# A change to a kernel

A Trainium2 kernel in Tile for eight cores. Each change is traced through the code before it is run; then its result is given, and at the end why.

## The inputs

From the reference program:

~~~python
kernel_name = 'mk_sandwich_d1_jaxref_r4_2120cc'
_drawn_inputs = setup_float32
def setup_float32(seed: int=0):
    np.random.seed(seed)
    _w = jnp.asarray
    def _L0_attn_setup():
        import jax, jax.numpy as jnp
        import numpy as np
        DIM = 512
        HIDDEN = 1024
        BATCH = 4
        SEQ = 512
        key = jax.random.key(0)
        ks = jax.random.split(key, 4)
        scale_in = 1.0 / np.sqrt(DIM)
        scale_out = 1.0 / np.sqrt(HIDDEN)
        return {'x': jax.random.normal(ks[0], (BATCH, SEQ, DIM), dtype=jnp.float32), 'W_in': jax.random.normal(ks[1], (HIDDEN, DIM), dtype=jnp.float32) * scale_in, 'b_in': jnp.zeros((HIDDEN,), dtype=jnp.float32), 'W_out': jax.random.normal(ks[2], (DIM, HIDDEN), dtype=jnp.float32) * scale_out, 'b_out': jnp.zeros((DIM,), dtype=jnp.float32), 'gamma': jnp.ones((HIDDEN,), dtype=jnp.float32), 'beta': jnp.zeros((HIDDEN,), dtype=jnp.float32)}
    _L0_attn_in = _L0_attn_setup()
    def _L0_ffn_setup():
        import jax, jax.numpy as jnp
        import numpy as np
        B, S, H, I = (1, 64, 512, 1536)
        def _quantized_matmul(x, w, scale):
            wq = w.astype(jnp.float8_e4m3fn).astype(x.dtype)
            y = jnp.einsum('bsi,io->bso', x, wq)
            return y * scale
        key = jax.random.key(0)
        ks = jax.random.split(key, 7)
        return {'x': jax.random.normal(ks[0], (B, S, H), dtype=jnp.float32), 'gate_w': jax.random.normal(ks[1], (H, I), dtype=jnp.float32) * 0.02, 'up_w': jax.random.normal(ks[2], (H, I), dtype=jnp.float32) * 0.02, 'down_w': jax.random.normal(ks[3], (I, H), dtype=jnp.float32) * 0.02, 'gate_scale': jax.random.uniform(ks[4], (I,), dtype=jnp.float32, minval=0.5, maxval=1.5), 'up_scale': jax.random.uniform(ks[5], (I,), dtype=jnp.float32, minval=0.5, maxval=1.5), 'down_scale': jax.random.uniform(ks[6], (H,), dtype=jnp.float32, minval=0.5, maxval=1.5)}
    _L0_ffn_in = _L0_ffn_setup()
    _d = {'L0_attn_x': _L0_attn_in['x'], 'L0_attn_W_in': _L0_attn_in['W_in'], 'L0_attn_b_in': _L0_attn_in['b_in'], 'L0_attn_W_out': _L0_attn_in['W_out'], 'L0_attn_b_out': _L0_attn_in['b_out'], 'L0_attn_gamma': _L0_attn_in['gamma'], 'L0_attn_beta': _L0_attn_in['beta'], 'L0_ffn_gate_w': _L0_ffn_in['gate_w'], 'L0_ffn_up_w': _L0_ffn_in['up_w'], 'L0_ffn_down_w': _L0_ffn_in['down_w'], 'L0_ffn_gate_scale': _L0_ffn_in['gate_scale'], 'L0_ffn_up_scale': _L0_ffn_in['up_scale'], 'L0_ffn_down_scale': _L0_ffn_in['down_scale']}
    _x0 = _d['L0_attn_x']
    _d['L0_attn_x'] = jax.random.normal(jax.random.fold_in(jax.random.key(0), 1), (2, 1024, 512), dtype=_x0.dtype)
    del _x0
    return _d
def setup_float32(seed=0):
    import zlib
    import numpy as np
    out = dict(_drawn_inputs(seed))
    spreads = {'L0_attn_b_in': (0.0, 0.1),
     'L0_attn_b_out': (0.0, 0.1),
     'L0_attn_gamma': (1.0, 0.2),
     'L0_attn_beta': (0.0, 0.1)}
    factors = {}
    for name, (base, spread) in spreads.items():
        noise = np.random.default_rng([zlib.crc32(name.encode()), seed]).standard_normal(out[name].shape)
        drawn = base * np.exp(spread * noise) if base else spread * noise
        out[name] = jnp.asarray(drawn.astype(out[name].dtype))
    for name, factor in factors.items():
        out[name] = (out[name] * factor).astype(out[name].dtype)
    return out
def setup_inputs():
    return {k: jnp.asarray(v).astype(jnp.bfloat16) for k, v in setup_float32(0).items()}
~~~

## The kernel

This version passes the check below.

~~~python
import numpy as np
import concourse.bass as bass
from concourse import mybir
from concourse.kernels.custom_comms.operand import get_peer_info
from concourse.libnrt import PhysicalAddress, logical_to_physical_core_id
from concourse.masks import make_identity
BF = mybir.dt.bfloat16
F32 = mybir.dt.float32
I32 = mybir.dt.int32
U16 = mybir.dt.uint16
ACT = mybir.ActivationFunctionType
OP = mybir.AluOpType
L = 8
H = L // 2
WARM = 64
TOK = 256
MEET = 5
HALO = WARM + L
HC = HALO // L
T = HALO + TOK
C = TOK // L
CC = C + 1
TC = HC + C
NS = 4
EPS = 1e-5
NQ = 1536
WORDER = (("d", 0), ("g", 0), ("g", 1), ("d", 1), ("g", 2), ("g", 3), ("d", 2), ("u", 0), ("u", 1), ("d", 3), ("u", 2), ("u", 3))
def input_shard_spec():
    return {}
def kernel(tc, ins, outs):
    nc = tc.nc
    x, out = ins["L0_attn_x"], outs[0]
    xf = x[:, :, :].rearrange("b s d -> (b s) d")
    w_in, w_out = ins["L0_attn_W_in"], ins["L0_attn_W_out"]
    pid_sp = nc.sync.partition_id()
    mask_np = np.ones((8, 128), np.float32)
    mask_np[0] = 0.0
    mask_np[4] = 0.0
    mask_dram = nc.inline_tensor(mask_np)
    with tc.tile_pool(name="const", bufs=1) as cp, tc.tile_pool(name="work", bufs=2) as wp, \
            tc.tile_pool(name="psz", bufs=6, space=bass.MemoryType.PSUM) as ppz, \
            tc.tile_pool(name="psb", bufs=2, space=bass.MemoryType.PSUM) as ppb, \
            tc.manual_schedule():
        def psz(shape, dt, nm):
            return ppz.tile(shape, dt, name=nm, tag="z")
        def psb(shape, dt, nm):
            return ppb.tile(shape, dt, name=nm, tag="b")
        win = [cp.tile([128, 2, 512], BF, name=f"win{i}") for i in range(4)]
        w_in_v = w_in[:, :].rearrange("(g p) d -> p g d", p=128)
        xt = [cp.tile([128, 512], BF, name=f"xt{i}") for i in range(2)]
        xh = cp.tile([HALO, 512], BF, name="xh")
        def half_rows(v, h):
            return v.rearrange("(c h e) d -> h c e d", h=2, e=H)[h]
        for i in range(2):
            nc.scalar.dma_start(out=win[i][:], in_=w_in_v[:, 2 * i:2 * i + 2, :])
        nc.sync.dma_start(out=xt[0][:], in_=half_rows(xf[bass.ds(pid_sp * TOK, TOK), :], 0))
        nc.sync.dma_start(out=xt[1][:], in_=half_rows(xf[bass.ds(pid_sp * TOK, TOK), :], 1))
        hoff = (pid_sp * TOK + (2048 - HALO)) % 2048
        nc.sync.dma_start(out=xh[:], in_=xf[bass.ds(hoff, HALO), :])
        for i in range(2, 4):
            nc.sync.dma_start(out=win[i][:], in_=w_in_v[:, 2 * i:2 * i + 2, :])
        mask = cp.tile([128, 1], F32, name="mask")
        nc.sync.dma_start(out=mask[:], in_=mask_dram[bass.ds(pid_sp, 1), :].rearrange("o p -> p o"))
        wout = cp.tile([128, 4, 1024], BF, name="wout")
        for i in range(2):
            nc.sync.dma_start(out=wout[:, 2 * i:2 * i + 2, :],
                              in_=w_out[256 * i:256 * i + 256, :].rearrange("(k p) h -> p k h", p=128))
        bout = cp.tile([1, 512], BF, name="bout")
        nc.sync.dma_start(out=bout[:], in_=ins["L0_attn_b_out"][:].rearrange("(o d) -> o d", o=1))
        gw = ins["L0_ffn_gate_w"][:, :].rearrange("(k p) i -> p k i", p=128)
        uw = ins["L0_ffn_up_w"][:, :].rearrange("(k p) i -> p k i", p=128)
        dw = ins["L0_ffn_down_w"][:, :].rearrange("(k p) h -> p k h", p=128)
        raw = {}
        dsc = cp.tile([128, 512], BF, name="dsc")
        for nm, k in WORDER:
            t = cp.tile([128, NQ], BF, name=f"raw{nm}{k}")
            if nm == "d":
                nc.sync.dma_start(out=t[:].rearrange("p (a h) -> p a h", a=3), in_=dw[:, 3 * k:3 * k + 3, :])
            else:
                nc.sync.dma_start(out=t[:], in_=(gw if nm == "g" else uw)[:, k, :])
            raw[nm, k] = t
        nc.sync.dma_start(out=dsc[:], in_=ins["L0_ffn_down_scale"][:].rearrange("(o d) -> o d", o=1).broadcast_to([128, 512]))
        ident = cp.tile([128, 128], BF, name="ident")
        make_identity(nc, ident[:])
        vec = cp.tile([48, 128], BF, name="vec")
        for nm, r0, n in (("L0_attn_gamma", 0, 8), ("L0_attn_b_in", 8, 8), ("L0_attn_beta", 16, 8),
                          ("L0_ffn_gate_scale", 24, 12), ("L0_ffn_up_scale", 36, 12)):
            nc.gpsimd.dma_start(out=vec[r0:r0 + n, :], in_=ins[nm][:].rearrange("(g p) -> g p", p=128))
        zero = cp.tile([128, 512], BF, name="zero")
        nc.vector.memset(zero[:], 0.0)
        stall = cp.tile([128, 9, 9], F32, name="stall")
        nc.vector.memset(stall[:], 0.0)
        nc.vector.memset(stall[:, :, 8:9], 512 * EPS)
        mvall = cp.tile([128, 9, 2], F32, name="mvall")
        rsall = cp.tile([128, 9], F32, name="rsall")
        mhalf = cp.tile([128, 1], F32, name="mhalf")
        nc.vector.memset(mhalf[:], -0.5)
        ones = cp.tile([1, 128], BF, name="ones")
        nc.vector.memset(ones[:], 1.0)
        onef = cp.tile([128, 1], F32, name="onef")
        nc.vector.memset(onef[:], 1.0)
        init = cp.tile([128, 2, CC], BF, name="init")
        nc.gpsimd.memset(init[:], 0.0)
        def spin(n, cols=512):
            wu = psz([128, 512], F32, "wu")
            for _ in range(n):
                nc.tensor.matmul(wu[:, :cols], lhsT=zero[:, :128], rhs=zero[:, :cols], start=True, stop=True)
        def stats(src, parts, n):
            nc.vector.bn_stats(out=stall[:parts, n, 0:6], in_=src)
            nc.vector.bn_aggr(out=mvall[:parts, n, :], in_=stall[:parts, n, :])
            nc.gpsimd.tensor_tensor(out=rsall[:parts, n:n + 1], in0=mvall[:parts, n, 1:2], in1=mhalf[:parts, :], op=OP.pow)
        def center(out, src, parts, n):
            nc.vector.tensor_scalar(out=out, in0=src, scalar1=mvall[:parts, n, 0:1], scalar2=rsall[:parts, n:n + 1],
                                    op0=OP.subtract, op1=OP.mult)
        winT = cp.tile([128, 8, 4, 128], BF, name="winT")
        def win_t(g, eng, ps=psb):
            pt = ps([128, 4, 128], BF, "pt")
            for k in range(4):
                nc.tensor.transpose(pt[:, k, :], win[g // 2][:, g % 2, k * 128:(k + 1) * 128], ident[:])
            (nc.vector.tensor_copy if eng is nc.vector else nc.scalar.copy)(winT[:, g, :, :], pt[:])
        xT = cp.tile([128, 4, T], BF, name="xT")
        xTm = xT[:, :, HALO:].rearrange("p k (c h e) -> p k h c e", h=2, e=H)
        def x_t(n, eng, ps=psb):
            parts = srcs[n][1]
            pt = ps([128, 4, 128], BF, "ptx")
            for k in range(4):
                nc.tensor.transpose(pt[:, k, :parts], xns[n][:parts, k * 128:(k + 1) * 128], ident[:parts, :parts])
            copy = nc.vector.tensor_copy if eng is nc.vector else nc.scalar.copy
            if n < 2:
                copy(xTm[:, :, n, :, :], pt[:].rearrange("p k (c e) -> p k c e", e=H))
            else:
                copy(xT[:, :, :HALO], pt[:, :, :HALO])
        srcs = ((xt[0], 128), (xt[1], 128), (xh, HALO))
        xns = [wp.tile([128, 512], BF, name=f"xn{n}") for n in range(3)]
        def bn(n):
            src, parts = srcs[n]
            nc.vector.bn_stats(out=stall[:parts, n, 0:6], in_=src[:, :])
        def agg(n):
            parts = srcs[n][1]
            nc.vector.bn_aggr(out=mvall[:parts, n, :], in_=stall[:parts, n, :])
            nc.gpsimd.tensor_tensor(out=rsall[:parts, n:n + 1], in0=mvall[:parts, n, 1:2], in1=mhalf[:parts, :], op=OP.pow)
        def norm(n):
            src, parts = srcs[n]
            center(xns[n][:parts, :], src[:, :], parts, n)
        spin(5)
        win_t(0, nc.scalar)
        win_t(1, nc.scalar)
        win_t(2, nc.scalar)
        win_t(3, nc.scalar)
        bn(0)
        agg(0)
        bn(2)
        agg(2)
        norm(0)
        bn(1)
        agg(1)
        norm(2)
        norm(1)
        spin(4)
        pv = psb([128, 48], BF, "pv")
        nc.tensor.transpose(pv[:], vec[:], ident[:48, :48])
        vT = cp.tile([128, 48], F32, name="vT")
        nc.vector.tensor_copy(vT[:], pv[:])
        x_t(0, nc.scalar)
        win_t(4, nc.scalar, psz)
        win_t(5, nc.scalar, psz)
        bias = cp.tile([128, 8], F32, name="bias")
        nc.vector.tensor_add(bias[:], vT[:, 8:16], vT[:, 16:24])
        for j in range(2):
            nc.gpsimd.tensor_scalar(out=init[:, j, 0:1], in0=mask[:], scalar1=-1.0, scalar2=1.0, op0=OP.mult, op1=OP.mult)
            nc.gpsimd.tensor_copy(init[:, j, 1:2], mask[:])
        diag = [cp.tile([128, 2, 128], BF, name=f"diag{i}") for i in range(NS)]
        for g in range(8):
            nc.gpsimd.tensor_scalar(out=diag[g // 2][:, g % 2, :], in0=ident[:], scalar1=vT[:, g:g + 1],
                                    scalar2=1.0, op0=OP.mult, op1=OP.mult)
        U = [cp.tile([128, 2, T], BF, name=f"U{i}") for i in range(NS)]
        Uv = [u[:].rearrange("p g (c e) -> p g c e", e=L) for u in U]
        pus = {}
        def u_mm(gs, n):
            for g in gs:
                if g not in pus:
                    pus[g] = psz([128, T], F32, "pu")
                pu, u = pus[g], U[g // 2]
                out = pu[:, HALO:].rearrange("p (c h e) -> p h c e", h=2, e=H)[:, n] if n < 2 else pu[:, :HALO]
                rhs = (lambda k: xTm[:, k, n, :, :]) if n < 2 else (lambda k: xT[:, k, :HALO])
                for k in range(4):
                    nc.tensor.matmul(out, lhsT=winT[:, g, k, :], rhs=rhs(k), start=(k == 0), stop=(k == 3), skip_group_check=True)
                if n == 2:
                    nc.vector.tensor_scalar(out=u[:, g % 2, :HALO], in0=pu[:, :HALO], scalar1=bias[:, g:g + 1], scalar2=mask[:, 0:1],
                                            op0=OP.add, op1=OP.mult)
                elif n == 1:
                    if g % 2:
                        nc.vector.tensor_scalar(out=u[:, g % 2, HALO:], in0=pu[:, HALO:], scalar1=bias[:, g:g + 1], scalar2=None, op0=OP.add)
                    else:
                        nc.scalar.activation(u[:, g % 2, HALO:], pu[:, HALO:], ACT.Identity, bias=bias[:, g:g + 1])
        u_mm((0, 1), 0)
        x_t(2, nc.vector)
        u_mm((2, 3), 0)
        x_t(1, nc.vector)
        u_mm(range(4), 2)
        win_t(6, nc.scalar)
        win_t(7, nc.scalar)
        u_mm(range(4), 1)
        u_mm(range(4, 8), 2)
        u_mm(range(4, 8), 0)
        u_mm(range(4, 8), 1)
        xc = [cp.tile([128, 512], F32, name=f"xc{h}") for h in range(2)]
        vx1 = cp.tile([128, 2], F32, name="vx1")
        nc.gpsimd.tensor_scalar(out=vx1[:], in0=mvall[:, 0:2, 1], scalar1=1.0, scalar2=1.0, op0=OP.add, op1=OP.mult)
        for h in range(2):
            nc.gpsimd.tensor_scalar(out=xc[h][:], in0=xt[h][:], scalar1=mvall[:, h, 0:1], scalar2=2.0 / 512, op0=OP.subtract, op1=OP.mult)
        woT = cp.tile([128, 8, 512], BF, name="woT")
        wot = {}
        def wout_t(g, half):
            if half == 0:
                wot[g] = psb([128, 4, 128], BF, "pto")
            for k in range(2 * half, 2 * half + 2):
                nc.tensor.transpose(wot[g][:, k, :], wout[:, k, g * 128:(g + 1) * 128], ident[:])
            if half:
                nc.vector.tensor_copy(woT[:, g, :], wot[g][:].rearrange("p a b -> p (a b)"))
        def quant(nm, k):
            r = raw[nm, k]
            tag = "d" if nm == "d" else "w"
            m = wp.tile([128, NQ], BF, name="qm" + tag)
            tt = wp.tile([128, NQ], BF, name="qt" + tag)
            yield lambda: nc.vector.tensor_scalar(out=m[:].bitcast(U16), in0=r[:].bitcast(U16), scalar1=0x7F80, scalar2=None, op0=OP.bitwise_and)
            yield lambda: nc.vector.tensor_scalar(out=m[:], in0=m[:], scalar1=2.0 ** -6, scalar2=24.0, op0=OP.max, op1=OP.mult)
            if nm == "d":
                nc.gpsimd.tensor_add(tt[:], r[:], m[:])
                nc.gpsimd.tensor_sub(r[:], tt[:], m[:])
            else:
                yield lambda: nc.vector.tensor_add(tt[:], r[:], m[:])
                yield lambda: nc.vector.tensor_sub(r[:], tt[:], m[:])
        def scale_down(k):
            v = raw["d", k][:].rearrange("p (a h) -> p a h", a=3)
            nc.vector.tensor_tensor(out=v, in0=v, in1=dsc[:].unsqueeze(1).broadcast_to([128, 3, 512]), op=OP.mult)
        def dve_work():
            todo = [quant(nm, k) for nm, k in WORDER]
            active = []
            while todo or active:
                if todo and len(active) < 2:
                    active.append(todo.pop(0))
                q = active.pop(0)
                op = next(q, None)
                if op:
                    yield op
                    active.append(q)
            for k in range(4):
                yield lambda k=k: scale_down(k)
        st0 = [cp.tile([128, 2, CC], BF, name=f"st{i}") for i in range(NS)]
        S = [[cp.tile([128, 2, CC, H], BF, name=f"S{h}_{i}") for i in range(NS)] for h in range(2)]
        AHEAD = 2
        def run(steps, after=None):
            zs = {}
            def prefill(n):
                if n < len(steps):
                    i, c0, cols, e, _, _ = steps[n]
                    zs[n] = psz([128, 2, CC], F32, "z")
                    nc.tensor.matmul(zs[n][:, :, :cols], lhsT=ident[:], rhs=Uv[i][:, :, c0:c0 + cols, e], start=True, stop=False,
                                     skip_group_check=True)
            for n in range(AHEAD):
                prefill(n)
            for n, (i, c0, cols, e, src, dst) in enumerate(steps):
                z = zs.pop(n)
                for j in range(2):
                    nc.tensor.matmul(z[:, j, :cols], lhsT=diag[i][:, j, :], rhs=src(j), start=False, stop=True, skip_group_check=True)
                nc.scalar.activation(dst, z[:, :, :cols], ACT.Tanh)
                prefill(n + AHEAD)
                if after:
                    after(n)
        def main_pass(lo, first):
            steps = []
            for t in range(L):
                h, e = divmod(t, H)
                for i in range(NS):
                    if e:
                        src = (lambda j, i=i, h=h, e=e: S[h][i][:, j, lo:, e - 1])
                    elif h:
                        src = (lambda j, i=i: S[0][i][:, j, lo:, H - 1])
                    else:
                        src = (lambda j, i=i: first(i, j))
                    steps.append((i, WARM // L + lo, CC - lo, t, src, S[h][i][:, :, lo:, e]))
            return steps
        pys = [None, None]
        def y_part(h, g):
            if g < 0:
                nc.tensor.matmul(pys[h][:], lhsT=ones[:], rhs=bout[:], start=True, stop=False)
            else:
                nc.tensor.matmul(pys[h][:], lhsT=S[h][g // 2][:, g % 2, 1:, :], rhs=woT[:, g, :], start=False, stop=(g == 7))
        steps = []
        cur = [init for _ in range(NS)]
        early = [cp.tile([128, 2, CC], BF, name=f"early{i}") for i in range(NS)]
        for k in range(WARM):
            for i in range(NS):
                nt = st0[i] if k == WARM - 1 else early[i] if k == WARM - L + MEET else wp.tile([128, 2, CC], BF, name=f"s{i}")
                steps.append((i, k // L, CC, k % L, (lambda j, t=cur[i]: t[:, j, :]), nt[:]))
                cur[i] = nt
        steps += main_pass(0, lambda i, j: st0[i][:, j, :])
        recv = [nc.dram_tensor(f"recv{h}", [8, 128, 512], BF) for h in range(2)]
        work = dve_work()
        def filler(n):
            k, i = divmod(n, NS)
            if i == NS - 1:
                if 2 <= k < 18:
                    wout_t((k - 2) // 2, k % 2)
                if k >= 18 or k % 2 == 0:
                    op = next(work, None)
                    if op:
                        op()
            if k == WARM + MEET:
                meet(i)
            if k == WARM + MEET + 1 and i == 0:
                edge_sum()
            if k == WARM + L - 1 and i == NS - 1:
                edge_up()
            if k >= WARM + H:
                m = n - (WARM + H) * NS
                if m == 0:
                    pys[0] = psb([128, 512], F32, "py")
                if m < 9:
                    y_part(0, m - 1)
        apart = cp.tile([128, NS, 2, C], BF, name="apart")
        edge = cp.tile([128, 1], F32, name="edge")
        flag0 = cp.tile([1, 1], F32, name="flag0")
        def meet(i):
            nc.vector.tensor_tensor(out=apart[:, i], in0=early[i][:, :, 1:], in1=S[MEET // H][i][:, :, :C, MEET % H], op=OP.not_equal)
        def edge_sum():
            nc.vector.tensor_reduce(out=edge[:], in_=apart[:].rearrange("p i g c -> p (i g c)"), axis=mybir.AxisListType.X, op=OP.add)
        def edge_up():
            pe = psz([1, 1], F32, "pe")
            nc.tensor.matmul(pe[:], lhsT=onef[:], rhs=edge[:], start=True, stop=True)
            nc.vector.tensor_copy(flag0[:], pe[:])
        def flagged(f):
            return nc.values_load(f[:].bitcast(I32), min_val=0, max_val=0x7FFFFFFF) > 0
        run(steps, filler)
        unmet = flagged(flag0)
        for op in work:
            op()
        D = cp.tile([128, NS, 2, C], BF, name="D")
        flag = cp.tile([1, 1], F32, name="flag")
        dabs = cp.tile([128, NS * 2 * C], BF, name="dabs")
        dsum = cp.tile([128, 1], F32, name="dsum")
        def differ(i, c0):
            nc.gpsimd.tensor_sub(D[:, i, :, c0:], st0[i][:, :, 1 + c0:], S[1][i][:, :, c0:C, H - 1])
        def flag_sum():
            nc.scalar.activation(dabs[:], D[:].rearrange("p i g c -> p (i g c)"), ACT.Abs, accum_out=dsum[:])
        def flag_up():
            pf = psz([1, 1], F32, "pf")
            nc.tensor.matmul(pf[:], lhsT=dsum[:], rhs=onef[:], start=True, stop=True)
            nc.scalar.copy(flag[:], pf[:])
        warm = cp.tile([128, 1], F32, name="warm")
        nc.scalar.activation(warm[:], mhalf[:], ACT.Silu)
        pys[1] = psb([128, 512], F32, "py")
        for g in range(-1, 6):
            y_part(1, g)
        res = [cp.tile([128, 512], BF, name=f"res{h}") for h in range(2)]
        x1 = [cp.tile([128, 512], F32, name=f"x1{i}") for i in range(2)]
        f = [cp.tile([128, 12, 128], BF, name=f"f{h}") for h in range(2)]
        hT = [[cp.tile([128, 2, 128], BF, name=f"hT{h}_{a}") for a in range(2)] for h in range(2)]
        hn = [[cp.tile([128, 256], BF, name=f"hn{h}_{a}") for a in range(2)] for h in range(2)]
        cov = cp.tile([128, 2], F32, name="cov")
        v2 = cp.tile([128, 2], F32, name="v2")
        mr = cp.tile([128, 2], F32, name="mr")
        m2 = cp.tile([128, 2], F32, name="m2")
        r2 = cp.tile([128, 2], F32, name="r2")
        def mid(h):
            n = 3 + h
            one = slice(h, h + 1)
            r, my = rsall[:, n:n + 1], mvall[:, n, 0:1]
            nc.vector.bn_stats(out=stall[:, n, 0:6], in_=pys[h][:])
            nc.vector.bn_aggr(out=mvall[:, n, :], in_=stall[:, n, :])
            nc.gpsimd.tensor_tensor(out=r, in0=mvall[:, n, 1:2], in1=mhalf[:], op=OP.pow)
            yield
            junk = wp.tile([128, 512], BF, name="junk")
            nc.vector.tensor_tensor_reduce(out=junk[:], in0=pys[h][:], in1=xc[h][:], scale=1.0, scalar=0.0, op0=OP.mult, op1=OP.add,
                                           accum_out=cov[:, one])
            yield
            nc.vector.scalar_tensor_tensor(out=v2[:, one], in0=r, scalar=-EPS, in1=cov[:, one], op0=OP.mult, op1=OP.add)
            nc.vector.tensor_scalar(out=v2[:, one], in0=v2[:, one], scalar1=r, scalar2=vx1[:, one], op0=OP.mult, op1=OP.add)
            nc.gpsimd.tensor_tensor(out=r2[:, one], in0=v2[:, one], in1=mhalf[:], op=OP.pow)
            nc.gpsimd.tensor_tensor(out=mr[:, one], in0=my, in1=r, op=OP.mult)
            nc.vector.scalar_tensor_tensor(out=x1[h][:], in0=pys[h][:], scalar=r, in1=xt[h][:], op0=OP.mult, op1=OP.add)
            nc.vector.tensor_scalar(out=m2[:, one], in0=my, scalar1=r, scalar2=mvall[:, h, 0:1], op0=OP.mult, op1=OP.add)
            yield
            for a in range(2):
                nc.vector.tensor_scalar(out=hn[h][a][:], in0=x1[h][:, 256 * a:256 * a + 256], scalar1=m2[:, one], scalar2=r2[:, one],
                                        op0=OP.subtract, op1=OP.mult)
            yield
            for a in range(2):
                pt = psz([128, 2, 128], BF, "pth")
                for k in range(2):
                    nc.tensor.transpose(pt[:, k, :], hn[h][a][:, k * 128:(k + 1) * 128], ident[:])
                (nc.vector.tensor_copy if a and h else nc.scalar.copy)(hT[h][a][:], pt[:])
        def shift(h):
            nc.gpsimd.tensor_scalar(out=x1[h][:], in0=x1[h][:], scalar1=mr[:, h:h + 1], scalar2=1.0, op0=OP.subtract, op1=OP.mult)
        def mids():
            first, other = mid(0), mid(1)
            next(first)
            yield
            next(first)
            next(first)
            next(first)
            next(other)
            yield first, other
        def again(n):
            for _ in range(n):
                for i in range(NS):
                    nc.vector.tensor_copy(st0[i][:, :, 1:], S[1][i][:, :, :C, H - 1])
                run(main_pass(1, lambda i, j: st0[i][:, j, 1:]))
        def recheck():
            for i in range(NS):
                differ(i, 1)
            flag_sum()
            flag_up()
            return flagged(flag)
        def from_the_start():
            pid = nc.partition_id()
            for i in range(NS):
                nc.vector.memset(S[1][i][:, :, 0, H - 1], 0.0)
            with tc.For_i(0, pid % 4 + 1) as b:
                rows = xf[bass.ds((pid // 4) * 1024 + b * TOK, TOK), :]
                for h in range(2):
                    nc.sync.dma_start(out=xt[h][:], in_=half_rows(rows, h))
                for h in range(2):
                    bn(h)
                    agg(h)
                    norm(h)
                    x_t(h, nc.scalar, psz)
                pus.clear()
                for g in range(8):
                    u_mm((g,), 0)
                    u_mm((g,), 1)
                with tc.For_i(0, C) as _:
                    again(1)
                for i in range(NS):
                    nc.vector.tensor_copy(S[1][i][:, :, 0, H - 1], S[1][i][:, :, C, H - 1])
        stages = mids()
        next(stages)
        for g in range(6, 8):
            y_part(1, g)
        first, other = next(stages)
        with tc.If(unmet):
            for i in range(NS):
                differ(i, 0)
            again(1)
            with tc.If(recheck()):
                again(4)
                with tc.If(recheck()):
                    from_the_start()
            for h in range(2):
                for g in range(-1, 8):
                    y_part(h, g)
            redo = mids()
            next(redo)
            next(redo)
        spin(4)
        next(first, None)
        next(other)
        def gate_up(h, j):
            pgu = psz([128, 2, 128], F32, "pgu")
            for a, nm in enumerate(("g", "u")):
                for k in range(4):
                    nc.tensor.matmul(pgu[:, a, :], lhsT=raw[nm, k][:, j * 128:(j + 1) * 128], rhs=hT[h][k // 2][:, k % 2, :],
                                     start=(k == 0), stop=(k == 3))
            sg = wp.tile([128, 128], BF, name="sg")
            nc.scalar.activation(sg[:], pgu[:, 0, :], ACT.Silu, scale=vT[:, 24 + j:25 + j])
            nc.vector.scalar_tensor_tensor(out=f[h][:, j, :], in0=pgu[:, 1, :], scalar=vT[:, 36 + j:37 + j], in1=sg[:],
                                           op0=OP.mult, op1=OP.mult)
        def down(h):
            pd = psb([128, 512], F32, "pd")
            for k in range(12):
                nc.tensor.matmul(pd[:], lhsT=f[h][:, k, :], rhs=raw["d", k // 3][:, (k % 3) * 512:(k % 3 + 1) * 512],
                                 start=(k == 0), stop=(k == 11))
            return pd
        def tail(h, pd):
            stats(pd[:], 128, 7 + h)
            y = wp.tile([128, 512], F32, name="y2")
            for a in (slice(0, 256), slice(256, 512)):
                center(y[:, a], pd[:, a], 128, 7 + h)
            for a in (slice(0, 256), slice(256, 512)):
                nc.vector.tensor_add(res[h][:, a], y[:, a], x1[h][:, a])
        of = out[:, :, :].rearrange("b s d -> (b s) d").rearrange("(r c h e) d -> h c e r d", r=8, h=2, e=H)
        ob = out[:, :, :].rearrange("b s d -> (b s) d").rearrange("(c h e) d -> h c (e d)", h=2, e=H)
        def gather(cc, h):
            engines = [mybir.EngineType.Pool, mybir.EngineType.SP] + ([mybir.EngineType.Activation] if h else [])
            for arm in tc.SwitchCoreId(engines):
                rank = arm.logical % 8
                pa = [PhysicalAddress.from_phys(logical_to_physical_core_id(arm.logical - rank + r, arm.node_id_4), node_id=arm.node_id_4)
                      for r in range(8)]
                if rank:
                    to = get_peer_info(arm.pa, pa[0])
                    cc.remote_dma(recv[h][rank], res[h][:], remote_sem=cc.sems[h], pid=to.peer_pid,
                                  routing_id=to.peer_routing_id, dma_engine_mask=to.peer_dma_mask)
                else:
                    cc.wait_entry_barrier(synchronizes=[recv[h][:]])
                    n = sum(bin(get_peer_info(pa[r], pa[0]).peer_dma_mask).count("1") for r in range(1, 8))
                    cc.wait_inc(cc.sems[h], n, acquire=[recv[h][:]])
                    nc.sync.dma_start(out=of[h, :, :, 0, :], in_=res[h][:])
                    for a, b in ((1, 4), (4, 8)):
                        (nc.scalar if h and a == 1 else nc.sync).dma_start(out=ob[h, a * C:b * C, :], in_=recv[h][a:b].rearrange("r (c e) d -> (r c) (e d)", e=H))
        with tc.collective(replica_groups=[list(range(8))], shared_outs=[recv[0][:], recv[1][:]], sems=2) as cc:
            for j in range(12):
                gate_up(0, j)
                if j in (0, 1, 4):
                    next(other, None)
            shift(0)
            shift(1)
            for j in range(2):
                gate_up(1, j)
            pd = down(0)
            for j in range(2, 6):
                gate_up(1, j)
            tail(0, pd)
            gather(cc, 0)
            for j in range(6, 12):
                gate_up(1, j)
            pd = down(1)
            tail(1, pd)
            gather(cc, 1)
~~~

## The check

Each version is built for the chip and then run in the instruction-level simulator with its race detector on. The run must end, and the outputs must be finite and agree with the reference within bounds. A version can fail by a data race, a semaphore race, a deadlock, NaN or inf, wrong values, a read of memory that it has not written, or a refusal by the build. The simulator fills memory that was never written with NaN and refuses most reads of bytes that still belong to an earlier tile. Tile gives a tile its slot at its first write; tiles of one tag take their slots in the order in which the code first writes them, while other ready work may be reordered; a deadlock over slots is found when the kernel is built.

## Change 1, to the kernel above

~~~diff
--- before.py
+++ after.py
@@ -14,7 +14,7 @@
 H = L // 2
 WARM = 64
 TOK = 256
-MEET = 5
+MEET = 4
 HALO = WARM + L
 HC = HALO // L
 T = HALO + TOK
@@ -282,11 +282,15 @@
                     steps.append((i, WARM // L + lo, CC - lo, t, src, S[h][i][:, :, lo:, e]))
             return steps
         pys = [None, None]
-        def y_part(h, g):
-            if g < 0:
-                nc.tensor.matmul(pys[h][:], lhsT=ones[:], rhs=bout[:], start=True, stop=False)
-            else:
-                nc.tensor.matmul(pys[h][:], lhsT=S[h][g // 2][:, g % 2, 1:, :], rhs=woT[:, g, :], start=False, stop=(g == 7))
+        HALVES = (slice(0, 256), slice(256, 512))
+        def y_bias(h):
+            for a in HALVES:
+                nc.tensor.matmul(pys[h][:, a], lhsT=ones[:], rhs=bout[:, a], start=True, stop=False, skip_group_check=True)
+        def y_main(h):
+            for a in HALVES:
+                for g in range(8):
+                    nc.tensor.matmul(pys[h][:, a], lhsT=S[h][g // 2][:, g % 2, 1:, :], rhs=woT[:, g, a], start=False, stop=(g == 7),
+                                     skip_group_check=True)
         steps = []
         cur = [init for _ in range(NS)]
         early = [cp.tile([128, 2, CC], BF, name=f"early{i}") for i in range(NS)]
@@ -311,14 +315,12 @@
                 meet(i)
             if k == WARM + MEET + 1 and i == 0:
                 edge_sum()
-            if k == WARM + L - 1 and i == NS - 1:
+            if k == WARM + MEET + 2 and i == NS - 1:
                 edge_up()
-            if k >= WARM + H:
-                m = n - (WARM + H) * NS
-                if m == 0:
-                    pys[0] = psb([128, 512], F32, "py")
-                if m < 9:
-                    y_part(0, m - 1)
+            if k in (WARM + 1, WARM + 2) and i == 1:
+                h = k - WARM - 1
+                pys[h] = psb([128, 512], F32, "py")
+                y_bias(h)
         apart = cp.tile([128, NS, 2, C], BF, name="apart")
         edge = cp.tile([128, 1], F32, name="edge")
         flag0 = cp.tile([1, 1], F32, name="flag0")
@@ -330,10 +332,13 @@
             pe = psz([1, 1], F32, "pe")
             nc.tensor.matmul(pe[:], lhsT=onef[:], rhs=edge[:], start=True, stop=True)
             nc.vector.tensor_copy(flag0[:], pe[:])
-        def flagged(f):
-            return nc.values_load(f[:].bitcast(I32), min_val=0, max_val=0x7FFFFFFF) > 0
         run(steps, filler)
-        unmet = flagged(flag0)
+        unmet = nc.alloc_registers("unmet")
+        def load_unmet(on):
+            for r in unmet:
+                if (r.engine == mybir.EngineType.DVE) == on:
+                    nc.reg_load(r, flag0[:].bitcast(I32))
+        load_unmet(False)
         for op in work:
             op()
         D = cp.tile([128, NS, 2, C], BF, name="D")
@@ -350,15 +355,18 @@
             nc.scalar.copy(flag[:], pf[:])
         warm = cp.tile([128, 1], F32, name="warm")
         nc.scalar.activation(warm[:], mhalf[:], ACT.Silu)
-        pys[1] = psb([128, 512], F32, "py")
-        for g in range(-1, 6):
-            y_part(1, g)
+        for h in range(2):
+            y_main(h)
         res = [cp.tile([128, 512], BF, name=f"res{h}") for h in range(2)]
         x1 = [cp.tile([128, 512], F32, name=f"x1{i}") for i in range(2)]
         f = [cp.tile([128, 12, 128], BF, name=f"f{h}") for h in range(2)]
         hT = [[cp.tile([128, 2, 128], BF, name=f"hT{h}_{a}") for a in range(2)] for h in range(2)]
         hn = [[cp.tile([128, 256], BF, name=f"hn{h}_{a}") for a in range(2)] for h in range(2)]
         cov = cp.tile([128, 2], F32, name="cov")
+        cov2 = cp.tile([128, 2, 2], F32, name="cov2")
+        ystall = cp.tile([128, 2, 15], F32, name="ystall")
+        nc.vector.memset(ystall[:], 0.0)
+        nc.vector.memset(ystall[:, :, 14:15], 512 * EPS)
         v2 = cp.tile([128, 2], F32, name="v2")
         mr = cp.tile([128, 2], F32, name="mr")
         m2 = cp.tile([128, 2], F32, name="m2")
@@ -367,20 +375,27 @@
             n = 3 + h
             one = slice(h, h + 1)
             r, my = rsall[:, n:n + 1], mvall[:, n, 0:1]
-            nc.vector.bn_stats(out=stall[:, n, 0:6], in_=pys[h][:])
-            nc.vector.bn_aggr(out=mvall[:, n, :], in_=stall[:, n, :])
+            junk = wp.tile([128, 512], BF, name="junk")
+            def covar(k):
+                a = HALVES[k]
+                nc.vector.tensor_tensor_reduce(out=junk[:, a], in0=pys[h][:, a], in1=xc[h][:, a], scale=1.0, scalar=0.0, op0=OP.mult,
+                                               op1=OP.add, accum_out=cov2[:, h, k:k + 1])
+            nc.vector.bn_stats(out=ystall[:, h, 0:6], in_=pys[h][:, HALVES[0]])
+            covar(0)
+            nc.vector.bn_stats(out=ystall[:, h, 6:12], in_=pys[h][:, HALVES[1]])
+            nc.vector.bn_aggr(out=mvall[:, n, :], in_=ystall[:, h, :])
             nc.gpsimd.tensor_tensor(out=r, in0=mvall[:, n, 1:2], in1=mhalf[:], op=OP.pow)
             yield
-            junk = wp.tile([128, 512], BF, name="junk")
-            nc.vector.tensor_tensor_reduce(out=junk[:], in0=pys[h][:], in1=xc[h][:], scale=1.0, scalar=0.0, op0=OP.mult, op1=OP.add,
-                                           accum_out=cov[:, one])
+            covar(1)
+            nc.vector.tensor_tensor(out=cov[:, one], in0=cov2[:, h, 0:1], in1=cov2[:, h, 1:2], op=OP.add)
             yield
             nc.vector.scalar_tensor_tensor(out=v2[:, one], in0=r, scalar=-EPS, in1=cov[:, one], op0=OP.mult, op1=OP.add)
+            nc.vector.tensor_scalar(out=m2[:, one], in0=my, scalar1=r, scalar2=mvall[:, h, 0:1], op0=OP.mult, op1=OP.add)
             nc.vector.tensor_scalar(out=v2[:, one], in0=v2[:, one], scalar1=r, scalar2=vx1[:, one], op0=OP.mult, op1=OP.add)
             nc.gpsimd.tensor_tensor(out=r2[:, one], in0=v2[:, one], in1=mhalf[:], op=OP.pow)
             nc.gpsimd.tensor_tensor(out=mr[:, one], in0=my, in1=r, op=OP.mult)
-            nc.vector.scalar_tensor_tensor(out=x1[h][:], in0=pys[h][:], scalar=r, in1=xt[h][:], op0=OP.mult, op1=OP.add)
-            nc.vector.tensor_scalar(out=m2[:, one], in0=my, scalar1=r, scalar2=mvall[:, h, 0:1], op0=OP.mult, op1=OP.add)
+            for a in HALVES:
+                nc.vector.scalar_tensor_tensor(out=x1[h][:, a], in0=pys[h][:, a], scalar=r, in1=xt[h][:, a], op0=OP.mult, op1=OP.add)
             yield
             for a in range(2):
                 nc.vector.tensor_scalar(out=hn[h][a][:], in0=x1[h][:, 256 * a:256 * a + 256], scalar1=m2[:, one], scalar2=r2[:, one],
@@ -412,7 +427,7 @@
                 differ(i, 1)
             flag_sum()
             flag_up()
-            return flagged(flag)
+            return nc.values_load(flag[:].bitcast(I32), min_val=0, max_val=0x7FFFFFFF) > 0
         def from_the_start():
             pid = nc.partition_id()
             for i in range(NS):
@@ -436,10 +451,9 @@
                     nc.vector.tensor_copy(S[1][i][:, :, 0, H - 1], S[1][i][:, :, C, H - 1])
         stages = mids()
         next(stages)
-        for g in range(6, 8):
-            y_part(1, g)
         first, other = next(stages)
-        with tc.If(unmet):
+        load_unmet(True)
+        with tc.If(nc.snap(unmet, donate=True, min_val=0, max_val=0x7FFFFFFF) > 0):
             for i in range(NS):
                 differ(i, 0)
             again(1)
@@ -448,12 +462,12 @@
                 with tc.If(recheck()):
                     from_the_start()
             for h in range(2):
-                for g in range(-1, 8):
-                    y_part(h, g)
+                y_bias(h)
+                y_main(h)
             redo = mids()
             next(redo)
             next(redo)
-        spin(4)
+        spin(3)
         next(first, None)
         next(other)
         def gate_up(h, j):
~~~

### Trace

1. The hunks, in order.
   - `MEET` goes from 5 to 4. It indexes `early` (k = 60), `meet` (k = 68) and `S[MEET // H][i][..., MEET % H]`.
   - `y_part` becomes `y_bias` and `y_main`, which write `pys[h]` in column halves 0:256 and 256:512 with `skip_group_check=True`.
   - `edge_up` moves to k = 70. `pys[0]` and `pys[1]` (tag "b") are first written at k = 65 and 66.
   - `flagged(flag0)` becomes `alloc_registers` plus `reg_load`, with DVE's load later, and `snap` at the `If`.
   - `y_main` runs for both halves of the tokens after `run`. New tiles are `cov2` and `ystall`.
   - `mid` is split by halves, and `junk` is now written in its first section.
   - `recheck` inlines its load. The redo calls `y_bias` then `y_main`. `spin(4)` becomes `spin(3)`.

2. `MEET`. `early[i]` is the state written when `k == WARM - L + MEET` = 60, and 60 % 8 = 4 is the step within a chunk. `meet` runs at k = 68, after main step t = 4, so h = 1 and e = 0: `S[1][i][:, :, :C, 0]`. Step 68 for that i has just issued its tanh into exactly that slice. Column c+1 of `early` against column c of S compares the same chunk, as before. All reads follow writes, for i = 0 through 3.

3. Flag order. `edge_sum` comes at k = 69, i = 0, after `meet(3)` at k = 68; both are on Vector. `edge_up` at k = 70, i = 3 multiplies `edge` by `onef` and copies to `flag0`. `flag0` is therefore written before `run` returns and before either `reg_load`. The loads cover complementary sets: `(r.engine == DVE) == on` with False, then True. Every register of `unmet` is loaded once before `nc.snap(unmet, ...)`. The Vector instructions between the two loads write no register. This closes.

4. Slots of tag "b", two in all. `wout_t` ends at k = 17 and its last copies release the slots. `pys[0]` takes one at k = 65, i = 1 and `pys[1]` the other at k = 66, i = 1. No "b" tile is first written between these and `down`, whose `pd` comes after `mid` has finished with `pys[0]`; `other` is advanced at j = 0, 1 and 4 before that. The second `pd` follows `pys[1]`. No cycle appears here.

5. Slots of "junk", two in all. First writes in order: `first` (#1), `other` (#2, now before the `If`, in `covar(0)`), redo's first (#3) and redo's other (#4). Could #4 wait on #2, whose `covar(1)` comes only after the `If`? #1 is released after `first`'s `covar(1)`, before the `If`, so #3 takes that slot. #3's last write is its own `covar(1)`, in redo's second `next`, before #4's first write. A slot taken from the free pool is thus available for #4 while #2 keeps the other. No deadlock follows unless slots rotate strictly, which nothing printed shows.

6. Statistics. `stall` held 9 = three triples, with 512·EPS in the last element of a zero-count triple. `ystall` is 15 = five triples: 0:6 from half 0, 6:12 from half 1, and 12:15 = (0, 0, 512·EPS). The two memsets precede `mid` on Vector, and index 14 is rewritten after the zero fill. The total count is 512, so the variance gains EPS as before. `cov2[:, h, 0]` and `[:, h, 1]` are both written before the add into `cov`. `m2` moves earlier but reads only `my`, `r` and `mvall[:, h, 0:1]`, all available. Each Vector instruction here has at most one PSUM tensor input: `pys` beside `xc` or `xt`. This closes.

7. The accumulation in `pys[h]`. The tile is [128, 512] F32, 2048 bytes per partition, exactly one bank. `y_bias(h)` issues, for a = 0:256, `start=True, stop=False`; then for a = 256:512, `start=True, stop=False`. `y_main(h)` then issues eight matmuls per half, all `start=False`. Are two open groups in one bank safe? The Trainium skill's PSUM page states that a first matmul clears the written bits over the whole 2 KiB bank in the quadrants it writes, whichever columns it covers, and that a second open group's start makes the first group's next matmul overwrite its partial sum.

8. By hand for h = 0. Bias half 0: all bits cleared, columns 0:256 hold `bout[0:256]`, bits 0:256 set. Bias half 1: M = 128, so all four quadrants; bits 0:511 cleared, columns 256:512 written, bits 256:512 set. Columns 0:256 keep their data with bits clear. `y_main` half 0, g = 0: bits clear, so it overwrites and sets them; `bout[0:256]` is gone. g = 1 to 7 then add correctly. Half 1, g = 0: bits set, so it adds onto the bias, and g = 1 to 7 follow. Result: columns 0:256 lack b_out and columns 256:512 have it. h = 1 behaves the same at k = 66. The old `y_part` had one 512-wide start, so it did not meet this. `skip_group_check=True` switches off the group check on these matmuls.

9. Could anything restore the bits between the bias and `y_main`? The intervening matmuls (`prefill`, the diag steps, `edge_up`) write "z" banks, and `y_bias(1)` (for `pys[0]`) and `y_main(0)` (for `pys[1]`) write the other `pys` tile; these are other banks. Nothing else writes `pys`. Inside the `If`, `y_bias` then `y_main` repeats the same pattern, so the redo does not mend it either.

10. Size of the error. `L0_attn_b_out` is drawn as 0.1 × normal, not zero. S is a tanh state and W_out is scaled by 1/32 over 1024 terms, so y has a spread below 1, roughly 0.7. The missing bias is then about 0.13 to 0.15 of y's normalised value in half the columns, entering `x1` directly and the FFN input through `hn`. Against an output spread near 1.7 this is several percent overall, finite, and far above bf16 rounding. The exact bound is not printed.

11. Remaining places. `spin(3)` only removes one warm-up matmul. PE's writes to `pys` and Vector's reads of it are on one tile, and both halves are issued before `mid` starts; Tile serialises same-bank pairs on two engines. `recheck` performs the same load as before.

12. Weighing. Steps 2 to 6 and 11 close. The fault of steps 7 to 9 is certain on every schedule, since TensorE's matmuls run in program order: the second start in `y_bias` clears the first half's written bits and the bias of columns 0:256 is overwritten. It raises no error and yields no NaN. The forecast is finite but wrong output. The remaining doubt is whether the tolerance admits the lost bias.

Verdict before the run: it gives wrong values (chance of passing: 14 in 100).

### Result

The version deadlocked.

~~~text
concourse.bass_interp.DeadlockException: Deadlock detected!
Tile junk_3598 (needed by I-2366, BassTileConditionalBlock from kernel.py::456) is waiting for a slot of tag 'junk' (without tag= or offset=, a tile's tag is its name) of pool 'work' (bufs=2); only 1 of that tag's slots is held (by junk_2358), but this control-flow block can't start until as many are free as its body uses.
If the tiles on a line above must be live at the same time, raise bufs= for their tag or give some of them another tag.
Core 0, ins I-3622, InstMatmult from kernel.py::107 deadlocked waiting for instruction I-2541, InstMatmult from kernel.py::354 to start in instruction I-3622
Core 0, ins I-3622, InstMatmult from kernel.py::107 deadlocked waiting for instruction I-2366, BassTileConditionalBlock from kernel.py::456 to start in instruction I-3622
Core 0, ins I-3622, InstMatmult from kernel.py::107 deadlocked waiting for instruction I-3551, InstMatmult from kernel.py::259 to start in instruction I-3622
Core 0, ins I-3622, InstMatmult from kernel.py::107 deadlocked waiting for instruction I-3220, InstMatmult from kernel.py::354 to start in instruction I-3622
Core 0, ins I-3622, InstMatmult from kernel.py::107 deadlocked waiting for instruction I-3373, InstMatmult from kernel.py::187 to start in instruction I-3622
Core 0, ins I-3623, InstMatmult from kernel.py::107 deadlocked waiting for instruction I-3551, InstMatmult from kernel.py::259 to start in instruction I-3623
Core 0, ins I-3623, InstMatmult from kernel.py::107 deadlocked waiting for instruction I-3622, InstMatmult from kernel.py::107 to start in instruction I-3623
Core 0, ins I-3623, InstMatmult from kernel.py::107 deadlocked waiting for instruction I-3373, InstMatmult from /op
~~~

## Trying a fix

The conditional block needs as many free "junk" slots as its body uses. The tag has `bufs=2`, and junk_2358 holds one. Change 1 moved `junk = wp.tile(...)` ahead of `mid`'s first `yield`. `other` now writes it in `covar(0)` before the `If` and again in `covar(1)` after it, so its slot is held across the block. The redo's two `mid` calls now both write a "junk" tile, where previously only `first` did. Two slots are needed and one is free; step 5 missed that rule. The matmuls at line 107 queue behind the block; the message is cut. A repair must keep no scratch tile live across the `If`: a tile per `covar` call does, without more buffers. Steps 7 and 8 also hold: `y_bias` must start its bank once.

~~~diff
--- before.py
+++ after.py
@@ -285,6 +285,5 @@
         HALVES = (slice(0, 256), slice(256, 512))
         def y_bias(h):
-            for a in HALVES:
-                nc.tensor.matmul(pys[h][:, a], lhsT=ones[:], rhs=bout[:, a], start=True, stop=False, skip_group_check=True)
+            nc.tensor.matmul(pys[h][:], lhsT=ones[:], rhs=bout[:], start=True, stop=False, skip_group_check=True)
         def y_main(h):
             for a in HALVES:
@@ -376,8 +375,8 @@
             one = slice(h, h + 1)
             r, my = rsall[:, n:n + 1], mvall[:, n, 0:1]
-            junk = wp.tile([128, 512], BF, name="junk")
             def covar(k):
                 a = HALVES[k]
-                nc.vector.tensor_tensor_reduce(out=junk[:, a], in0=pys[h][:, a], in1=xc[h][:, a], scale=1.0, scalar=0.0, op0=OP.mult,
+                junk = wp.tile([128, 256], BF, name="junk")
+                nc.vector.tensor_tensor_reduce(out=junk[:], in0=pys[h][:, a], in1=xc[h][:, a], scale=1.0, scalar=0.0, op0=OP.mult,
                                                op1=OP.add, accum_out=cov2[:, h, k:k + 1])
             nc.vector.bn_stats(out=ystall[:, h, 0:6], in_=pys[h][:, HALVES[0]])
~~~

Each "junk" tile now has one write and no reader, so both slots can be free when the block starts, and `other` takes a fresh one afterwards. The two slots shrink from 512 to 256 columns. The single bias start sets all 512 columns' bits, so both halves accumulate, as `prefill` and its half-tile matmuls already do. What remains is the split register load around the `If`, which the deadlock may have hidden; it looks complete. Chance of passing: 85 in 100.

The patched version passed the check.

The run confirms that the patched version builds and passes; it was not run on a chip. The patch cures the fault and gives up two things: the bias matmul in halves, and scratch shared by both `covar` calls. The bias hunk had no run of its own. "A repair must keep no scratch tile live across the `If`" is too strong: one tile in pool `cp` would do. The register load is not split "around the `If`": both `load_unmet` calls precede it.

## Why change 1 failed

The deciding rule, from the message and the patched run, is that a conditional block none of whose tiles of a tag holds a slot yet starts only once that tag has as many free slots as the body uses, at most `bufs`. The slot held at entry could not come free first: `other`'s `covar(1)` is traced after the block and reads `pys[1]`, which the body rewrites. Before the change, `other`'s scratch tile was first written after the `If`, so that tag had no slot held at entry.

On a chip. The build stops while the instructions are being ordered, so no program exists and nothing reaches a chip.

The trace in hindsight. Step 5 went wrong. It found the right tag, count and holder, then closed with "No deadlock follows unless slots rotate strictly". It assumed that the slots of a block need only be free one by one as its tiles are first written. Tile schedules everything inside an `If` as a discrete unit, so the body's two tiles had to be reckoned against what is free at entry.

Steps 7 and 8 named another fault, which stands on the PSUM page. No run showed it: change 1 stopped at the deadlock, and the patched version no longer has it, because its `y_bias` is one 512-wide matmul. Step 12 ranked that fault first only because step 5 had closed.

To carry over. Count the body's tiles, but no more than `bufs`: the patched body writes three "junk" tiles, two for `first` and one for `other`, and builds with `bufs=2`.
